# A change to a kernel

A Trainium2 kernel in Tile for eight cores. Each change is traced through the code before it is run; then its result is given, and at the end why.

## The reference

~~~python
import numpy as np
import jax
import jax.numpy as jnp
def _softmax(x, axis=-1):
    return jax.nn.softmax(x, axis=axis)
def _gelu(x):
    return jax.nn.gelu(x, approximate=True)
def _silu(x):
    return jax.nn.silu(x)
def _sigmoid(x):
    return jax.nn.sigmoid(x)
def _layernorm(x, axis=-1, eps=1e-05):
    m = jnp.mean(x, axis=axis, keepdims=True)
    v = jnp.var(x, axis=axis, keepdims=True)
    return (x - m) / jnp.sqrt(v + eps)
def _scatter_add(tgt, idx, src, axis=0):
    return tgt.at[idx].add(src)
def _segment_sum(src, seg, n):
    return jax.ops.segment_sum(src, seg, n)
kernel_name = 'mk_seq_preln_d1_jaxref_r2_fc97ed'
def setup_float32(seed: int=0):
    np.random.seed(seed)
    _w = jnp.asarray
    def _L0_attn_setup():
        import jax, jax.numpy as jnp
        import numpy as np
        EPS = 1e-08
        def unit_projection(x):
            f = jnp.fft.fft(x)
            f = f / (jnp.abs(f) + EPS)
            return jnp.fft.ifft(f).real
        def bind(a, b):
            return jnp.fft.ifft(jnp.fft.fft(a) * jnp.fft.fft(b)).real
        def unbind(s, a):
            return jnp.fft.ifft(jnp.fft.fft(s) * jnp.conj(jnp.fft.fft(a))).real
        key = jax.random.key(0)
        B, S, D = (4, 2048, 512)
        ks = jax.random.split(key, 7)
        scale = 1.0 / np.sqrt(D)
        x = jax.random.normal(ks[0], (B, S, D), dtype=jnp.float32)
        Wq = jax.random.uniform(ks[1], (D, D), jnp.float32, -scale, scale)
        bq = jax.random.uniform(ks[2], (D,), jnp.float32, -scale, scale)
        Wk = jax.random.uniform(ks[3], (D, D), jnp.float32, -scale, scale)
        bk = jax.random.uniform(ks[4], (D,), jnp.float32, -scale, scale)
        Wv = jax.random.uniform(ks[5], (D, D), jnp.float32, -scale, scale)
        bv = jax.random.uniform(ks[6], (D,), jnp.float32, -scale, scale)
        return {'x': x, 'Wq': Wq, 'bq': bq, 'Wk': Wk, 'bk': bk, 'Wv': Wv, 'bv': bv}
    _L0_attn_in = _L0_attn_setup()
    def _L0_ffn_setup():
        import jax, jax.numpy as jnp
        import numpy as np
        DIM = 512
        DEPTH = 7
        PAR = 8
        N_NODES = 2 ** (DEPTH + 1) - 1
        WIDTH = PAR * N_NODES
        key = jax.random.key(0)
        k1, k2, k3, k4 = jax.random.split(key, 4)
        init_k = float(np.sqrt(1.0 / DIM))
        init_k2 = float(np.sqrt(1.0 / ((DEPTH + 1) * PAR)))
        oldx = jax.random.normal(k1, (4, 1024, DIM), dtype=jnp.float32)
        W_in = jax.random.uniform(k2, (WIDTH, DIM), jnp.float32, -init_k, init_k)
        b_in = jax.random.uniform(k3, (WIDTH,), jnp.float32, -init_k, init_k)
        W_out = jax.random.uniform(k4, (DIM, WIDTH), jnp.float32, -init_k2, init_k2)
        return {'oldx': oldx, 'W_in': W_in, 'b_in': b_in, 'W_out': W_out}
    _L0_ffn_in = _L0_ffn_setup()
    _d = {'L0_attn_x': _L0_attn_in['x'], 'L0_attn_Wq': _L0_attn_in['Wq'], 'L0_attn_bq': _L0_attn_in['bq'], 'L0_attn_Wk': _L0_attn_in['Wk'], 'L0_attn_bk': _L0_attn_in['bk'], 'L0_attn_Wv': _L0_attn_in['Wv'], 'L0_attn_bv': _L0_attn_in['bv'], 'L0_ffn_W_in': _L0_ffn_in['W_in'], 'L0_ffn_b_in': _L0_ffn_in['b_in'], 'L0_ffn_W_out': _L0_ffn_in['W_out']}
    _x0 = _d['L0_attn_x']
    _d['L0_attn_x'] = jax.random.normal(jax.random.fold_in(jax.random.key(0), 1), (2, 4096, 512), dtype=_x0.dtype)
    del _x0
    return _d
def reference_float32(L0_attn_x, L0_attn_Wq, L0_attn_bq, L0_attn_Wk, L0_attn_bk, L0_attn_Wv, L0_attn_bv, L0_ffn_W_in, L0_ffn_b_in, L0_ffn_W_out):
    def _L0_attn_ref(x, Wq, bq, Wk, bk, Wv, bv):
        import jax, jax.numpy as jnp
        import numpy as np
        EPS = 1e-08
        def unit_projection(x):
            f = jnp.fft.fft(x)
            f = f / (jnp.abs(f) + EPS)
            return jnp.fft.ifft(f).real
        def bind(a, b):
            return jnp.fft.ifft(jnp.fft.fft(a) * jnp.fft.fft(b)).real
        def unbind(s, a):
            return jnp.fft.ifft(jnp.fft.fft(s) * jnp.conj(jnp.fft.fft(a))).real
        query = unit_projection(jnp.einsum('bsd,ed->bse', x, Wq) + bq)
        keys = unit_projection(jnp.einsum('bsd,ed->bse', x, Wk) + bk)
        values = unit_projection(jnp.einsum('bsd,ed->bse', x, Wv) + bv)
        x_k = bind(keys, values)
        s = jnp.cumsum(x_k, axis=1)
        out = unbind(s, query)
        return out
    def _L0_ffn_ref(oldx, W_in, b_in, W_out):
        import jax, jax.numpy as jnp
        import numpy as np
        DIM = 512
        DEPTH = 7
        PAR = 8
        N_NODES = 2 ** (DEPTH + 1) - 1
        WIDTH = PAR * N_NODES
        x = oldx.reshape(-1, DIM)
        B = x.shape[0]
        logits = x @ W_in.T + b_in
        decisions = (logits > 0).astype(jnp.int32).reshape(B, PAR, N_NODES)
        acts = jax.nn.silu(logits).reshape(B, PAR, N_NODES)
        current = jnp.zeros((B, PAR), dtype=jnp.int32)
        dmap = jax.nn.one_hot(current, N_NODES, dtype=acts.dtype)
        for d in range(DEPTH):
            cur_platform = 2 ** d - 1
            next_platform = 2 ** (d + 1) - 1
            moves = jnp.take_along_axis(decisions, current[..., None], axis=2)[..., 0]
            current = (current - cur_platform) * 2 + moves + next_platform
            dmap = dmap + jax.nn.one_hot(current, N_NODES, dtype=acts.dtype)
        masked = acts * jax.lax.stop_gradient(dmap)
        out = masked.reshape(B, WIDTH) @ W_out.T
        return out.reshape(oldx.shape)
    x = L0_attn_x
    x = x + _L0_attn_ref(_layernorm(x, axis=-1), L0_attn_Wq, L0_attn_bq, L0_attn_Wk, L0_attn_bk, L0_attn_Wv, L0_attn_bv)
    x = x + _L0_ffn_ref(_layernorm(x, axis=-1), L0_ffn_W_in, L0_ffn_b_in, L0_ffn_W_out)
    return x
_drawn_inputs = setup_float32
def setup_float32(seed=0):
    import zlib
    import numpy as np
    out = dict(_drawn_inputs(seed))
    spreads = {}
    factors = {'L0_ffn_b_in': 5.354}
    for name, (base, spread) in spreads.items():
        noise = np.random.default_rng([zlib.crc32(name.encode()), seed]).standard_normal(out[name].shape)
        drawn = base * np.exp(spread * noise) if base else spread * noise
        out[name] = jnp.asarray(drawn.astype(out[name].dtype))
    for name, factor in factors.items():
        out[name] = (out[name] * factor).astype(out[name].dtype)
    return out
def setup_inputs():
    return {k: jnp.asarray(v).astype(jnp.bfloat16) for k, v in setup_float32(0).items()}
def reference(**inputs):
    out = reference_float32(**{k: v.astype(jnp.float32) for k, v in inputs.items()})
    return jax.tree.map(lambda v: v.astype(jnp.bfloat16), out)
~~~

## The kernel

This version passes the check below. Parts that the changes do not touch are left out, as marked.

~~~python
import ml_dtypes
import numpy as np
import concourse.bass as bass
import concourse.tile as tile
from concourse import mybir
from concourse.libnrt import PhysicalAddress
from concourse.replica_groups import get_dma_mask_from_physical, logical_to_physical_core_id
BF = mybir.dt.bfloat16
HF = mybir.dt.float16
F32 = mybir.dt.float32
ALU = mybir.AluOpType
ACTF = mybir.ActivationFunctionType
# ... lines 13 to 15 left out
D = 512
# ... lines 17 to 20 left out
NG = 2
NJ = 4
NT = 8
# ... lines 24 to 71 left out
def _carry_tables():
    m = np.zeros((8, NG, 8, NJ, NT, 128))
    for pid in range(8):
        base = pid - pid % 4
        for g in range(NG):
            for j in range(NJ):
                for gg in range(g + 1):
                    for r in range(base, base + 4):
                        if gg < g or r < pid:
                            m[pid, gg, r, :, g * NJ + j, :] = 1
# ... lines 82 to 138 stand in the diff
    x_d = ins["L0_attn_x"]
    out_d = outs[0]
    fwd, inv = _dft_tables()
    anc_i, anc_l, r_i, r_l = _tree_tables()
    tri = np.triu(np.ones((128, 128)))
    onecol = np.zeros((128, NJ, NJ))
    for j in range(NJ):
        onecol[:, j, j] = 1
    small = np.concatenate([np.eye(128), tri, anc_i, anc_l, onecol.reshape(128, -1)], axis=1)
# ... lines 148 to 152 left out
    c_carry = nc.inline_tensor(_bf(_carry_tables()), name="c_carry")
    from contextlib import ExitStack
    with ExitStack() as st:
# ... lines 156 to 168 stand in the diff
        seq = nc.sync.snap(pid % 4)
        x_sb = [C([128, NJ, D], BF, f"x{g}") for g in range(NG)]
        wraw = {n: wpool.tile([128, 4, D], BF, name=f"wr{n}", tag="wr") for n in "kvq"}
        wfix = {n: wpool.tile([128, 4, D], HF, name=f"wf{n}", tag="wf") for n in "kvq"}
        wcol = {n: C([128, 4], F32, f"wc{n}") for n in "kvq"}
        bcol = {n: C([128, 4, 1], BF, f"bc{n}") for n in "kvq"}
        fw_sb = C([128, 2, D], HF, "fw")
        iv_sb = C([128, 4, D // 2], HF, "iv")
        idh_sb = C([128, 128], HF, "idh")
        sm_sb = C([128, 4 * 128 + NJ * NJ], BF, "sm")
        r_sb = C([128, 2], F32, "r")
# ... lines 180 to 213 left out
        anc_sb = [sm_sb[:, 256:384], sm_sb[:, 384:512]]
        one_sb = sm_sb[:, 512 : 512 + NJ * NJ].rearrange("p (j c) -> p j c", j=NJ)
        eps_ln = C([128, 1], F32, "eps_ln")
        nc.vector.memset(eps_ln[:], LN_EPS)
        eps_u = C([128, 1], F32, "eps_u")
        nc.vector.memset(eps_u[:], EPS)
        tiny = C([128, 1], F32, "tiny")
# ... lines 221 to 228 stand in the diff
        rs1 = [C([128, NJ], F32, f"rs1{g}") for g in range(NG)]
        xnT = [C([128, NJ, 4, 128], HF, f"xnT{g}") for g in range(NG)]
        kv = [C([128, NJ, D], HF, f"kv{g}") for g in range(NG)]
        qn = [C([128, NJ, D], HF, f"qn{g}") for g in range(NG)]
        tot = [C([NJ, D], HF, f"tot{g}") for g in range(NG)]
        tall = C([8 * NT, D], HF, "tall")
        wmine = C([128, 2048], BF, "wmine")
        wall = C([128, 8, 2048], BF, "wall")
        x2 = x_sb
        mv2 = [C([128, NJ, 2], F32, f"mv2{g}") for g in range(NG)]
        rs2 = [C([128, NJ], F32, f"rs2{g}") for g in range(NG)]
        xn2T = [C([128, 4, NJ * 128], BF, f"xn2T{g}") for g in range(NG)]
        msk = [C([128, 16, NJ * 128], BF, "msk0"), None]
        batches = [("", [])]
        sets = {"log": "natural_log_exp_and_others", "silu": "silu_and_others"}
        def after(ins_, other):
            tc.add_manual_dep(
                ins_.ins, other.ins.name,
                mybir.DependencyInfo(mybir.DependencyClass.NoSync, mybir.DependencyReason.DATA),
                reason="activation tables",
            )
        def act(kind, *a, **k):
            if batches[-1][0] != kind:
                load = nc.scalar.preload_act_table_set(sets[kind])
                for other in batches[-1][1]:
                    after(load, other)
                batches.append((kind, [load]))
            ins_ = nc.scalar.activation(*a, **k)
# ... lines 257 to 263 stand in the diff
        def transposes(tp, src):
            for k in range(4):
# ... lines 266 to 272 stand in the diff
                nc.gpsimd.tensor_tensor(wf[:, 2:4, D - 1 : D], bc[:, 0:2, :], bc[:, 2:4, :], ALU.subtract)
            def shift(k):
# ... lines 275 to 288 stand in the diff
                def mms(h=h, box=box):
                    pa = box["pa"] = psb.tile([128, 2, D], F32, name="pbig", tag="pbig")
                    for mm in range(2):
                        m = 2 * h + mm
                        for par in range(2):
                            for k in range(2):
                                nc.tensor.matmul(
                                    pa[:, mm, par * 256 : (par + 1) * 256],
                                    wf[:, 2 * par + k, m * 128 : (m + 1) * 128],
                                    fw_sb[:, k, par * 256 : (par + 1) * 256],
                                    start=(k == 0), stop=(k == 1),
                                )
                def evac(m, box=box):
                    nc.scalar.copy(
# ... lines 303 to 314 stand in the diff
                nc.vector.bn_stats(box["bs"][:], src)
            def ve():
# ... lines 317 to 351 stand in the diff
            def add(eng):
                q = box["sq"]
                eng.tensor_tensor(q[:, :, 1:256], q[:, :, 1:256], q[:, :, 257:512], ALU.add)
# ... lines 355 to 373 stand in the diff
                x = a()[:, im] if i == 1 else a()[:, rr]
                eng.tensor_tensor(box[f"t{i}"][:, 0:255], x, b()[:, im], ALU.mult)
            def first():
                box[key] = dst()
                tt(box[key][:, re], a()[:, re], b()[:, re], ALU.mult)
                tt(box[key][:, im], a()[:, im], b()[:, rr], ALU.mult)
            def second():
                d = box[key]
# ... lines 382 to 393 stand in the diff
                project(g, j, "k", pb[:, 0, :])
                project(g, j, "v", pb[:, 1, :])
            def raw():
                box["raw"] = ework.tile([128, 2, D], BF, name="raw2", tag="raw2")
                nc.scalar.copy(box["raw"][:], box["pb"][:])
# ... lines 399 to 422 stand in the diff
                nc.scalar.copy(box["raw"][:], box["pb"][:])
# ... lines 424 to 442 stand in the diff
                    inc = cc.remote_dma_broadcast_einops(
# ... lines 444 to 459 stand in the diff
                    else:
                        c = k - 4
# ... lines 462 to 468 stand in the diff
                        )
# ... lines 470 to 477 stand in the diff
                    inc = cc.remote_dma_broadcast_einops(
# ... lines 479 to 504 stand in the diff
                        start=(k < 2), stop=(k >= 2),
                    )
            def halves():
                u = box["u"] = ework.tile([128, D], HF, name="u", tag="u")
                eo = box["eo"]
                tt(u[:, 0:256], eo[:, 0:256], eo[:, 256:512], ALU.add)
                tt(u[:, 256:512], eo[:, 0:256], eo[:, 256:512], ALU.subtract)
            def norm():
                box["xn2"] = ework.tile([128, D], BF, name="xn2", tag="xn2")
                nc.vector.tensor_scalar(
# ... lines 515 to 542 stand in the diff
                    box["pb"] = psb.tile([128, 2, D], F32, name="pbig", tag="pbig")
                for k in range(4):
                    o = k * 256 + c * 128
                    nc.tensor.matmul(
                        box["pb"][:, c, :], wall[:, t, o : o + 128], xn2T[g][:, k, :], start=(k == 0), stop=(k == 3)
                    )
            def silu(c):
                if c == 0:
                    box["ac"] = work.tile([128, 2, D], BF, name="ac", tag="ac")
                act("silu", box["ac"][:, c, :], box["pb"][:, c, :], ACTF.Silu, bias=bi_sb[:, c, t : t + 1])
            def decide():
# ... lines 554 to 586 stand in the diff
                        wall[:, c // 2, 1024 + (c % 2) * 512 : 1024 + (c % 2 + 1) * 512],
                        start=(c == 0), stop=(c == 15),
# ... lines 589 to 597 stand in the diff
            pc = g * NJ + j
            if True:
                for arm in tc.SwitchCoreId([POOL, SP], n=128):
# ... lines 601 to 603 left out
                    mask = get_dma_mask_from_physical(arm.pa.phys, root)
                    cc.remote_dma(
                        gath[:, pc, rank, :], y, remote_sem=cc.sems[pc],
                        pid=pa.pnc, routing_id=pa.rid, dma_engine_mask=mask,
                    )
                    if rank == 0:
                        total = 0
                        for r in range(8):
                            src = logical_to_physical_core_id(arm.logical - rank + r, 0)
                            total += get_dma_mask_from_physical(src, root).bit_count()
# ... lines 614 to 632 stand in the diff
                one.fn()
        print("plan", max(a.end for a in att), max(f.end for f in f0), max(o.end for o in o0), [round(a.end, 1) for a in kvs + qs + att])
        early_st.close()
# ... lines 636 to 643 stand in the diff
                    send(0, j, gath, cc)
# ... lines 645 to 652 stand in the diff
~~~

## The check

Each version is built for the chip and then run in the instruction-level simulator with its race detector on. The run must end, and the outputs must be finite and agree with the reference within bounds. A version can fail by a data race, a semaphore race, a deadlock, NaN or inf, wrong values, a read of memory that it has not written, or a refusal by the build. The simulator fills memory that was never written with NaN and refuses most reads of bytes that still belong to an earlier tile. Tile gives a tile its slot at its first write; tiles of one tag take their slots in the order in which the code first writes them, while other ready work may be reordered; a deadlock over slots is found when the kernel is built.

## Change 1, to the kernel above

~~~diff
--- before.py
+++ after.py
@@ -82,57 +82,82 @@
                         elif r == pid:
                             m[pid, gg, r, :j, g * NJ + j, :] = 1
     return m.reshape(8, 8 * NT, NT, 128)
+RANKS = {
+    "fk": 90, "fv": 85, "fq": 30, "ex0": 60, "ex1": 20, "sw": 30, "f0": -100, "o0": -120,
+    **{f"ln{t}": 40 if t < 4 else 20 for t in range(8)},
+    **{f"kv{t}": 40 if t < 4 else 0 for t in range(8)},
+    **{f"q{t}": 30 if t < 4 else 0 for t in range(8)},
+    **{f"at{t}": 30 if t < 4 else 0 for t in range(8)},
+}
 class Step:
-    def __init__(self, eng, cost, fn, deps, take, give, rank, at):
+    def __init__(self, eng, cost, fn, deps, take, give, at, job):
         self.eng, self.cost, self.fn, self.deps = eng, cost, fn, deps
-        self.take, self.give, self.rank, self.at = take, give, rank, at
+        self.take, self.give, self.at, self.job = take, give, at, job
         self.start = self.end = None
 class Plan:
     LAG = 0.12
-    def __init__(self, slots):
+    SLACK = 0.1
+    def __init__(self, slots, ranks):
         self.steps = []
-        self.slots = {k: [0.0] * n for k, n in slots.items()}
-    def add(self, eng, cost, fn, deps=(), take=(), give=(), rank=0.0, at=0.0):
-        one = Step(eng, cost, fn, [d for d in deps if d is not None], take, give, rank, at)
+        self.slots = slots
+        self.ranks = ranks
+        self.job = ""
+    def add(self, eng, cost, fn, deps=(), take=(), give=(), at=0.0):
+        one = Step(eng, cost, fn, [d for d in deps if d is not None], take, give, at, self.job)
         self.steps.append(one)
         return one
     def order(self):
+        slots = {k: [0.0] * n for k, n in self.slots.items()}
         users = {id(one): [] for one in self.steps}
+        waits = {id(one): len(one.deps) for one in self.steps}
         for one in self.steps:
+            one.start = one.end = None
             for d in one.deps:
                 users[id(d)].append(one)
-        tail = {}
+        tail, prio, ready = {}, {}, {}
         for one in reversed(self.steps):
-            tail[id(one)] = one.cost + max([self.LAG + tail[id(u)] for u in users[id(one)]], default=0.0)
-        free = {}
-        left = list(self.steps)
+            i = id(one)
+            tail[i] = one.cost + max([self.LAG + tail[id(u)] for u in users[i]], default=0.0)
+            prio[i] = tail[i] + self.ranks.get(one.job, 0.0)
+            ready[i] = one.at
+        open_ = {}
+        for one in self.steps:
+            if not waits[id(one)]:
+                open_.setdefault(one.eng, []).append(one)
+        free, left = {}, len(self.steps)
         while left:
-            best = None
-            for one in left:
-                if any(d.end is None for d in one.deps):
+            pick = None
+            for eng, ones in open_.items():
+                now = free.get(eng, 0.0)
+                cands = []
+                for one in ones:
+                    t = max(ready[id(one)], now)
+                    for r in one.take:
+                        t = max(t, min(slots[r]) + self.LAG if slots[r] else 1e9)
+                    cands.append((t, -prio[id(one)], one))
+                if not cands:
                     continue
-                if any(not self.slots[r] for r in one.take):
-                    continue
-                ready = max(
-                    [one.at, free.get(one.eng, 0.0)]
-                    + [d.end + (self.LAG if d.eng != one.eng else 0.06) for d in one.deps]
-                    + [min(self.slots[r]) + self.LAG for r in one.take]
-                )
-                key = (round(ready, 2), -(tail[id(one)] + one.rank))
-                slot = best.get(one.eng) if best else None
-                if best is None:
-                    best = {}
-                if slot is None or key < slot[0]:
-                    best[one.eng] = (key, ready, one)
-            _, ready, one = min(best.values(), key=lambda b: b[0])
+                lim = min(c[0] for c in cands) + (self.SLACK if eng != "-" else 0.0)
+                c = min((c for c in cands if c[0] <= lim), key=lambda c: (c[1], c[0]))
+                if pick is None or c[0] < pick[0]:
+                    pick = c
+            t, _, one = pick
+            assert t < 1e8, "no slot"
             for r in one.take:
-                self.slots[r].remove(min(self.slots[r]))
-            one.start, one.end = ready, ready + one.cost
+                slots[r].remove(min(slots[r]))
+            one.start, one.end = t, t + one.cost
             if one.eng != "-":
                 free[one.eng] = one.end
             for r in one.give:
-                self.slots[r].append(one.end)
-            left.remove(one)
+                slots[r].append(one.end)
+            open_[one.eng].remove(one)
+            for u in users[id(one)]:
+                i = id(u)
+                ready[i] = max(ready[i], one.end + (self.LAG if u.eng != one.eng else 0.06))
+                waits[i] -= 1
+                if not waits[i]:
+                    open_.setdefault(u.eng, []).append(u)
+            left -= 1
         return sorted(self.steps, key=lambda one: (one.start, one.end))
 def kernel(tc, ins, outs):
     nc = tc.nc
@@ -156,13 +181,15 @@
         const = st.enter_context(tc.tile_pool(name="const", bufs=1))
         work = st.enter_context(tc.tile_pool(name="work", bufs=2))
         psb = st.enter_context(tc.tile_pool(name="psb", bufs=2, space=bass.MemoryType.PSUM))
-        ps1 = st.enter_context(tc.tile_pool(name="ps1", bufs=1, space=bass.MemoryType.PSUM))
+        ps1 = st.enter_context(tc.tile_pool(name="ps1", bufs=4, space=bass.MemoryType.PSUM))
+        def bank(shape, dt):
+            return ps1.tile(shape, dt, name="bank", tag="bank")
         early_st = ExitStack()
         early = early_st.enter_context(tc.tile_pool(name="early", bufs=1))
         ework = early_st.enter_context(tc.tile_pool(name="ework", bufs=3))
         wpool = early_st.enter_context(tc.tile_pool(name="wpool", bufs=2))
         EARLY = {"win", "wout", "fw", "iv", "wmine"} | {p + n for p in ("wr", "wf", "A") for n in "kvq"}
-        EARLY |= {"xn0", "xn1", "xn2"} | {p + str(g) for p in ("xnT", "kv", "qn") for g in range(NG)}
+        EARLY |= {"xn0", "xn1", "xn2", "xn3"} | {p + str(g) for p in ("xnT", "kv", "qn") for g in range(NG)}
         def C(shape, dt, name):
             return (early if name in EARLY else const).tile(shape, dt, name=name, tag=name)
         pid = nc.sync.partition_id()
@@ -221,8 +248,8 @@
         nc.vector.memset(tiny[:], TINY)
         expo = C([128, NJ], F32, "expo")
         nc.gpsimd.memset(expo[:], -0.5)
-        xns = [C([128, D], HF, f"xn{i}") for i in range(3)]
-        for i in range(3):
+        xns = [C([128, D], HF, f"xn{i}") for i in range(4)]
+        for i in range(4):
             nc.gpsimd.memset(xns[i][:, D - 1 : D], 1.0)
         A = {n: C([128, 4, D], HF, f"A{n}") for n in "kvq"}
         mv1 = [C([128, NJ, 2], F32, f"mv1{g}") for g in range(NG)]
@@ -257,7 +284,7 @@
             after(ins_, batches[-1][1][0])
             batches[-1][1].append(ins_)
             return ins_
-        plan = Plan({"pbig": 2, "pout": 2, "tp": 1, "pc": 1, "kv": 3, "q": 2, "att": 3, "xn0": 1, "xn1": 1, "xn2": 1, "ac": 2, "wr": 2})
+        plan = Plan({"pbig": 2, "bank": 4, "kv": 3, "q": 2, "att": 3, "xn0": 1, "xn1": 1, "xn2": 1, "xn3": 1, "ac": 2}, RANKS)
         P, S, V, G, N = "PE", "ACT", "DVE", "POOL", "-"
         tt = nc.vector.tensor_tensor
         re, im, rr = slice(0, NF), slice(NF, D), slice(1, 256)
@@ -266,7 +293,7 @@
                 nc.tensor.transpose(
                     tp[:, k, :], src[:, k * 128 : (k + 1) * 128], idh_sb[:] if src.dtype == HF else ident
                 )
-        def fold(n, at, rank):
+        def fold(n, at):
             w, wf, bc = wraw[n], wfix[n], bcol[n]
             def edge():
                 nc.gpsimd.tensor_tensor(wf[:, 0:2, D - 1 : D], bc[:, 0:2, :], bc[:, 2:4, :], ALU.add)
@@ -275,14 +302,14 @@
                 nc.vector.tensor_scalar(
                     wf[:, k, 0 : D - 1], wf[:, k, 0 : D - 1], wcol[n][:, k : k + 1], None, ALU.subtract
                 )
-            a = plan.add(V, 0.6, lambda: tt(wf[:, 0:2, :], w[:, 0:2, :], w[:, 2:4, :], ALU.add), rank=rank, at=at)
+            a = plan.add(V, 0.6, lambda: tt(wf[:, 0:2, :], w[:, 0:2, :], w[:, 2:4, :], ALU.add), at=at)
             a = plan.add(
-                V, 0.6, lambda: tt(wf[:, 2:4, :], w[:, 0:2, :], w[:, 2:4, :], ALU.subtract), [a], rank=rank, at=at
-            )
-            a = plan.add(V, 0.07, lambda: nc.vector.tensor_copy(wcol[n][:], wf[:, :, D - 1]), [a], rank=rank)
-            b = plan.add(G, 0.3, edge, [a], rank=rank)
+                V, 0.6, lambda: tt(wf[:, 2:4, :], w[:, 0:2, :], w[:, 2:4, :], ALU.subtract), [a], at=at
+            )
+            a = plan.add(V, 0.07, lambda: nc.vector.tensor_copy(wcol[n][:], wf[:, :, D - 1]), [a])
+            b = plan.add(G, 0.3, edge, [a])
             for k in range(4):
-                a = plan.add(V, 0.26, lambda k=k: shift(k), [a], rank=rank)
+                a = plan.add(V, 0.26, lambda k=k: shift(k), [a])
             done = []
             for h in range(2):
                 box = {}
@@ -303,12 +330,12 @@
                         A[n][:, m, :].rearrange("p (r q c) -> p q r c", r=2, q=2),
                         box["pa"][:, m % 2, :].rearrange("p (q r c) -> p q r c", q=2, r=2),
                     )
-                c = plan.add(P, 1.6, mms, [a, b], ["pbig"], rank=rank)
-                c = plan.add(S, 0.48, lambda m=2 * h, evac=evac: evac(m), [c], rank=rank)
-                c = plan.add(S, 0.48, lambda m=2 * h + 1, evac=evac: evac(m), [c], give=["pbig"], rank=rank)
+                c = plan.add(P, 1.6, mms, [a, b], ["pbig"])
+                c = plan.add(S, 0.48, lambda m=2 * h, evac=evac: evac(m), [c])
+                c = plan.add(S, 0.48, lambda m=2 * h + 1, evac=evac: evac(m), [c], give=["pbig"])
                 done.append(c)
             return done
-        def stats(src, mv, rs, j, deps, rank, at=0.0):
+        def stats(src, mv, rs, j, deps, at=0.0):
             box = {}
             def bn():
                 box["bs"] = work.tile([128, 6], F32, name="bs", tag="bs", bufs=8)
@@ -317,35 +344,35 @@
                 nc.vector.bn_aggr(mv[:, j, :], box["bs"][:])
                 box["ve"] = work.tile([128, 1], F32, name="ve", tag="ve", bufs=8)
                 nc.vector.tensor_scalar(box["ve"][:], mv[:, j, 1:2], LN_EPS, None, ALU.add)
-            a = plan.add(V, 0.6, bn, deps, rank=rank, at=at)
-            a = plan.add(V, 0.2, ve, [a], rank=rank)
+            a = plan.add(V, 0.6, bn, deps, at=at)
+            a = plan.add(V, 0.2, ve, [a])
             return plan.add(
                 G, 0.4, lambda: nc.gpsimd.tensor_tensor(rs[:, j : j + 1], box["ve"][:], expo[:, 0:1], ALU.pow),
-                [a], rank=rank,
-            )
-        def ln1(g, j, at, rank):
-            a = stats(x_sb[g][:, j, :], mv1[g], rs1[g], j, [], rank, at)
+                [a],
+            )
+        def ln1(g, j, at):
+            a = stats(x_sb[g][:, j, :], mv1[g], rs1[g], j, [], at)
             box = {}
             def norm():
-                xn = xns[j % 3]
+                xn = xns[(g * NJ + j) % 4]
                 nc.vector.tensor_scalar(
                     xn[:, 0 : D - 1], x_sb[g][:, j, 0 : D - 1], mv1[g][:, j, 0:1], rs1[g][:, j : j + 1],
                     ALU.subtract, ALU.mult,
                 )
             def flip():
-                box["tp"] = ps1.tile([128, 4, 128], HF, name="tp", tag="tp")
-                transposes(box["tp"], xns[j % 3])
-            a = plan.add(V, 0.35, norm, [a], [f"xn{j % 3}"], rank=rank)
-            a = plan.add(P, 0.35, flip, [a], ["tp"], [f"xn{j % 3}"], rank=rank)
+                box["bank"] = bank([128, 4, 128], HF)
+                transposes(box["bank"], xns[(g * NJ + j) % 4])
+            a = plan.add(V, 0.35, norm, [a], [f"xn{(g * NJ + j) % 4}"])
+            a = plan.add(P, 0.35, flip, [a], ["bank"], [f"xn{(g * NJ + j) % 4}"])
             if j % 2:
-                return plan.add(S, 0.48, lambda: nc.scalar.copy(xnT[g][:, j], box["tp"][:]), [a], (), ["tp"], rank=rank)
+                return plan.add(S, 0.48, lambda: nc.scalar.copy(xnT[g][:, j], box["bank"][:]), [a], (), ["bank"])
             return plan.add(
-                V, 0.33, lambda: nc.vector.tensor_copy(xnT[g][:, j], box["tp"][:]), [a], (), ["tp"], rank=rank
+                V, 0.33, lambda: nc.vector.tensor_copy(xnT[g][:, j], box["bank"][:]), [a], (), ["bank"]
             )
         def project(g, j, n, dst):
             for k in range(4):
                 nc.tensor.matmul(dst, xnT[g][:, j, k, :], A[n][:, k, :], start=(k == 0), stop=(k == 3))
-        def magnitudes(box, n, a, rank):
+        def magnitudes(box, n, a):
             def sq():
                 box["sq"] = ework.tile([128, n, D], BF, name=f"sq{n}", tag=f"sq{n}")
                 tt(box["sq"][:], box["raw"][:], box["raw"][:], ALU.mult)
@@ -355,19 +382,19 @@
             def ln():
                 box["v"] = ework.tile([128, n, 258], F32, name=f"amp{n}", tag=f"amp{n}")[:, :, 0:NF]
                 act("log", box["v"], box["sq"][:, :, 0:NF], ACTF.Ln, bias=tiny[:])
-            a = plan.add(V, 0.6 if n == 2 else 0.34, sq, [a], rank=rank)
+            a = plan.add(V, 0.6 if n == 2 else 0.34, sq, [a])
             if n == 2:
-                a = plan.add(V, 0.34, lambda: add(nc.vector), [a], rank=rank)
+                a = plan.add(V, 0.34, lambda: add(nc.vector), [a])
             else:
-                a = plan.add(G, 0.6, lambda: add(nc.gpsimd), [a], rank=rank)
+                a = plan.add(G, 0.6, lambda: add(nc.gpsimd), [a])
             c = 0.62 if n == 2 else 0.31
-            a = plan.add(S, c, ln, [a], rank=rank)
-            a = plan.add(S, c - 0.05, lambda: act("log", box["v"], box["v"], ACTF.Exp, scale=0.5), [a], rank=rank)
-            return plan.add(S, c, lambda: act("log", box["v"], box["v"], ACTF.Ln, bias=eps_u[:]), [a], rank=rank)
+            a = plan.add(S, c, ln, [a])
+            a = plan.add(S, c - 0.05, lambda: act("log", box["v"], box["v"], ACTF.Exp, scale=0.5), [a])
+            return plan.add(S, c, lambda: act("log", box["v"], box["v"], ACTF.Ln, bias=eps_u[:]), [a])
         def rescale(dst, src, r):
             tt(dst[:, 0:NF], src[:, 0:NF], r[:, 0:NF], ALU.mult)
             tt(dst[:, NF:D], src[:, NF:D], r[:, 1:256], ALU.mult)
-        def cplx(box, dst, a, b, conj, dt, key, deps, rank, pool):
+        def cplx(box, dst, a, b, conj, dt, key, deps, pool):
             def t(i):
                 box[f"t{i}"] = ework.tile([128, 256], dt, name=f"t{i}{key}", tag=f"t{i}{key}")
                 eng = nc.gpsimd if pool[i - 1] else nc.vector
@@ -382,12 +409,12 @@
                 tt(d[:, rr], d[:, rr], box["t1"][:, 0:255], ALU.add if conj else ALU.subtract)
                 tt(d[:, im], d[:, im], box["t2"][:, 0:255], ALU.subtract if conj else ALU.add)
             m = [
-                plan.add(G if pool[i] else V, 0.65 if pool[i] else 0.2, lambda i=i: t(i + 1), deps, rank=rank)
+                plan.add(G if pool[i] else V, 0.65 if pool[i] else 0.2, lambda i=i: t(i + 1), deps)
                 for i in range(2)
             ]
-            m.append(plan.add(V, 0.4, first, deps, rank=rank))
-            return plan.add(V, 0.4, second, m, rank=rank)
-        def keys_values(g, j, deps, rank):
+            m.append(plan.add(V, 0.4, first, deps))
+            return plan.add(V, 0.4, second, m)
+        def keys_values(g, j, deps):
             box = {}
             def mms():
                 pb = box["pb"] = psb.tile([128, 2, D], F32, name="pbig", tag="pbig")
@@ -399,24 +426,24 @@
             def rec():
                 box["r"] = ework.tile([128, 258], BF, name="rec2", tag="rec2")
                 act("log", box["r"][:, 0:NF], box["v"][:, 0], ACTF.Exp, scale=-1.0)
-            a = plan.add(P, 2.2, mms, deps, ["kv", "pbig"], rank=rank)
-            raw_ = plan.add(S, 0.9, raw, [a], (), ["pbig"], rank=rank)
-            a = magnitudes(box, 2, raw_, rank)
+            a = plan.add(P, 2.2, mms, deps, ["kv", "pbig"])
+            raw_ = plan.add(S, 0.9, raw, [a], (), ["pbig"])
+            a = magnitudes(box, 2, raw_)
             a = plan.add(
                 G, 0.7,
                 lambda: nc.gpsimd.tensor_tensor(box["v"][:, 0], box["v"][:, 0], box["v"][:, 1], ALU.add),
-                [a], rank=rank,
-            )
-            a = plan.add(S, 0.31, rec, [a], rank=rank)
+                [a],
+            )
+            a = plan.add(S, 0.31, rec, [a])
             b = cplx(
                 box, lambda: ework.tile([128, D], BF, name="prod", tag="prod"), lambda: box["raw"][:, 0],
-                lambda: box["raw"][:, 1], False, BF, "k", [raw_], rank, (True, True),
-            )
-            return plan.add(V, 0.4, lambda: rescale(kv[g][:, j], box["k"], box["r"]), [a, b], (), ["kv"], rank=rank)
-        def queries(g, j, deps, rank):
+                lambda: box["raw"][:, 1], False, BF, "k", [raw_], (True, True),
+            )
+            return plan.add(V, 0.4, lambda: rescale(kv[g][:, j], box["k"], box["r"]), [a, b], (), ["kv"])
+        def queries(g, j, deps):
             box = {}
             def mms():
-                box["pb"] = psb.tile([128, 1, D], F32, name="pout", tag="pout")
+                box["pb"] = bank([128, 1, D], F32)
                 project(g, j, "q", box["pb"][:, 0])
             def raw():
                 box["raw"] = ework.tile([128, 1, D], BF, name="raw1", tag="raw1", bufs=2)
@@ -424,19 +451,19 @@
             def rec():
                 box["r"] = ework.tile([128, 258], BF, name="rec1", tag="rec1", bufs=2)
                 act("log", box["r"][:, 0:NF], box["v"][:, 0], ACTF.Exp, scale=-1.0)
-            a = plan.add(P, 1.1, mms, deps, ["q", "pout"], rank=rank)
-            a = plan.add(S, 0.48, raw, [a], (), ["pout"], rank=rank)
-            a = magnitudes(box, 1, a, rank)
-            a = plan.add(S, 0.28, rec, [a], rank=rank)
+            a = plan.add(P, 1.1, mms, deps, ["q", "bank"])
+            a = plan.add(S, 0.48, raw, [a], (), ["bank"])
+            a = magnitudes(box, 1, a)
+            a = plan.add(S, 0.28, rec, [a])
             return plan.add(
-                V, 0.4, lambda: rescale(qn[g][:, j], box["raw"][:, 0], box["r"]), [a], (), ["q"], rank=rank
-            )
-        def exchange(g, deps, rank):
+                V, 0.4, lambda: rescale(qn[g][:, j], box["raw"][:, 0], box["r"]), [a], (), ["q"]
+            )
+        def exchange(g, deps):
             box = {}
             dst = tall[32 * g : 32 * (g + 1), :]
             def mms(j):
                 if j == 0:
-                    box["pt"] = psb.tile([NJ, D], F32, name="pout", tag="pout")
+                    box["pt"] = bank([NJ, D], F32)
                 nc.tensor.matmul(box["pt"][:], one_sb[:, j, :], kv[g][:, j, :], start=(j == 0), stop=(j == NJ - 1))
             def send():
                 with tc.collective(replica_groups=GROUP, shared_outs=[dst], sems=1) as cc:
@@ -444,16 +471,16 @@
                         dst, tot[g][:], remote_sem=cc.sems[0], repeat="R p c -> S (R p) c"
                     )
                     cc.wait_inc(cc.sems[0], inc, acquire=[dst])
-            a = plan.add(P, 1.1, lambda: [mms(j) for j in range(NJ)], deps, ["pout"], rank=rank)
-            a = plan.add(V, 0.6, lambda: nc.vector.tensor_copy(tot[g][:], box["pt"][:]), [a], (), ["pout"], rank=rank)
-            a = plan.add(N, 0.5, send, [a], rank=rank)
-            return plan.add(N, 4.0, lambda: None, [a], rank=rank)
-        def share_weights(at, deps, rank):
+            a = plan.add(P, 1.1, lambda: [mms(j) for j in range(NJ)], deps, ["bank"])
+            a = plan.add(V, 0.6, lambda: nc.vector.tensor_copy(tot[g][:], box["pt"][:]), [a], (), ["bank"])
+            a = plan.add(N, 0.5, send, [a])
+            return plan.add(N, 4.0, lambda: None, [a])
+        def share_weights(at, deps):
             prev, done = list(deps), []
             for k in range(6):
                 box = {}
                 def flip(k=k, box=box):
-                    tp = box["tp"] = ps1.tile([128, 4, 128], BF, name="tp", tag="tp")
+                    tp = box["bank"] = bank([128, 4, 128], BF)
                     if k < 4:
                         for c in range(2):
                             nc.tensor.transpose(tp[:, c, :], win_sb[:, c, k * 128 : (k + 1) * 128], ident)
@@ -462,7 +489,7 @@
                         for i in range(4):
                             nc.tensor.transpose(tp[:, i, :], wout_sb[:, i, c * 127 : c * 127 + 128], ident)
                 def evac(k=k, box=box):
-                    tp = box["tp"]
+                    tp = box["bank"]
                     if k < 4:
                         nc.vector.tensor_copy(
                             wmine[:, k * 256 : (k + 1) * 256], tp[:, 0:2, :].rearrange("p c n -> p (c n)")
@@ -470,8 +497,8 @@
                     else:
                         o = 1024 + (k - 4) * 512
                         nc.vector.tensor_copy(wmine[:, o : o + 512], tp[:].rearrange("p k e -> p (k e)"))
-                a = plan.add(P, 0.2 if k < 4 else 0.35, flip, prev, ["tp"], rank=rank, at=at)
-                a = plan.add(V, 0.2 if k < 4 else 0.33, evac, [a], (), ["tp"], rank=rank)
+                a = plan.add(P, 0.2 if k < 4 else 0.35, flip, prev, ["bank"], at=at)
+                a = plan.add(V, 0.2 if k < 4 else 0.33, evac, [a], (), ["bank"])
                 done.append(a)
             def send():
                 with tc.collective(replica_groups=GROUP, shared_outs=[wall[:]], sems=1) as cc:
@@ -479,26 +506,26 @@
                         wall[:], wmine[:], remote_sem=cc.sems[0], repeat="R p c -> S p R c"
                     )
                     cc.wait_inc(cc.sems[0], inc, acquire=[wall[:]])
-            a = plan.add(N, 0.5, send, done, rank=rank)
-            return plan.add(N, 14.0, lambda: None, [a], rank=rank)
-        def attend(g, j, deps, rank):
+            a = plan.add(N, 0.5, send, done)
+            return plan.add(N, 14.0, lambda: None, [a])
+        def attend(g, j, deps):
             box = {}
             n = 32 * (g + 1)
             def tri():
-                po = box["po"] = psb.tile([128, D], F32, name="pout", tag="pout")
+                po = box["po"] = bank([128, D], F32)
                 nc.tensor.matmul(po[:], tri_sb, kv[g][:, j, :], start=True, stop=False)
                 nc.tensor.matmul(po[:], carry_sb[0:n, g * NJ + j, :], tall[0:n, :], start=False, stop=True)
             def copy(dst, src, eng=nc.scalar.copy):
                 box[dst] = ework.tile([128, D], HF, name=dst, tag=dst)
                 nc.scalar.copy(box[dst][:], box[src][:])
             def flip():
-                box["tp"] = ps1.tile([128, 4, 128], HF, name="tp", tag="tp")
-                transposes(box["tp"], box["a"])
+                box["bank"] = bank([128, 4, 128], HF)
+                transposes(box["bank"], box["a"])
             def flipped():
                 box["pT"] = ework.tile([128, 4, 128], HF, name="pT", tag="pT")
-                nc.scalar.copy(box["pT"][:], box["tp"][:])
+                nc.scalar.copy(box["pT"][:], box["bank"][:])
             def ifft():
-                po = box["po"] = psb.tile([128, D], F32, name="pout", tag="pout")
+                po = box["po"] = bank([128, D], F32)
                 for k in (0, 2, 1, 3):
                     nc.tensor.matmul(
                         po[:, (k % 2) * 256 : (k % 2 + 1) * 256], box["pT"][:, k, :], iv_sb[:, k, :],
@@ -515,28 +542,28 @@
                     box["xn2"][:], x2[g][:, j, :], mv2[g][:, j, 0:1], rs2[g][:, j : j + 1], ALU.subtract, ALU.mult
                 )
             def flip2():
-                box["tp"] = ps1.tile([128, 4, 128], BF, name="tp", tag="tp")
-                transposes(box["tp"], box["xn2"])
-            a = plan.add(P, 0.55, tri, deps, ["att", "pout"], rank=rank)
-            a = plan.add(S, 0.48, lambda: copy("s", "po"), [a], (), ["pout"], rank=rank)
+                box["bank"] = bank([128, 4, 128], BF)
+                transposes(box["bank"], box["xn2"])
+            a = plan.add(P, 0.55, tri, deps, ["att", "bank"])
+            a = plan.add(S, 0.48, lambda: copy("s", "po"), [a], (), ["bank"])
             a = cplx(
                 box, lambda: ework.tile([128, D], HF, name="p", tag="p"), lambda: box["s"],
-                lambda: qn[g][:, j], True, HF, "a", [a], rank, (False, False),
-            )
-            a = plan.add(P, 0.35, flip, [a], ["tp"], rank=rank)
-            a = plan.add(S, 0.48, flipped, [a], (), ["tp"], rank=rank)
-            a = plan.add(P, 0.6, ifft, [a], ["pout"], rank=rank)
-            a = plan.add(S, 0.48, lambda: copy("eo", "po"), [a], (), ["pout"], rank=rank)
-            a = plan.add(V, 0.4, halves, [a], rank=rank)
-            a = plan.add(V, 0.33, lambda: tt(x2[g][:, j, :], box["u"][:], x_sb[g][:, j, :], ALU.add), [a], rank=rank)
-            a = stats(x2[g][:, j, :], mv2[g], rs2[g], j, [a], rank)
-            a = plan.add(V, 0.33, norm, [a], rank=rank)
-            a = plan.add(P, 0.35, flip2, [a], ["tp"], ["att"], rank=rank)
+                lambda: qn[g][:, j], True, HF, "a", [a], (False, False),
+            )
+            a = plan.add(P, 0.35, flip, [a], ["bank"])
+            a = plan.add(S, 0.48, flipped, [a], (), ["bank"])
+            a = plan.add(P, 0.6, ifft, [a], ["bank"])
+            a = plan.add(S, 0.48, lambda: copy("eo", "po"), [a], (), ["bank"])
+            a = plan.add(V, 0.4, halves, [a])
+            a = plan.add(V, 0.33, lambda: tt(x2[g][:, j, :], box["u"][:], x_sb[g][:, j, :], ALU.add), [a])
+            a = stats(x2[g][:, j, :], mv2[g], rs2[g], j, [a])
+            a = plan.add(V, 0.33, norm, [a])
+            a = plan.add(P, 0.35, flip2, [a], ["bank"], ["att"])
             return plan.add(
-                S, 0.48, lambda: nc.scalar.copy(xn2T[g][:, :, j * 128 : (j + 1) * 128], box["tp"][:]),
-                [a], (), ["tp"], rank=rank,
-            )
-        def ffn_in(g, t, deps, tables, rank):
+                S, 0.48, lambda: nc.scalar.copy(xn2T[g][:, :, j * 128 : (j + 1) * 128], box["bank"][:]),
+                [a], (), ["bank"],
+            )
+        def ffn_in(g, t, deps, tables):
             box = {}
             def mms(c):
                 if c == 0:
@@ -554,33 +581,29 @@
                 box["dec"] = work.tile([128, D], BF, name="dec", tag="dec")
                 nc.vector.tensor_scalar(box["dec"][:], box["ac"][:, 0, :], 0.0, None, ALU.is_gt)
             def count(c):
-                if g:
-                    tag = "tp" if c else "pc"
-                else:
-                    tag = "pc"
-                box["pc"] = ps1.tile([128, D], F32, name="pc", tag=tag)
-                nc.tensor.matmul(box["pc"][:], anc_sb[c], box["dec"][:], start=True, stop=True)
+                box["bank"] = bank([128, D], F32)
+                nc.tensor.matmul(box["bank"][:], anc_sb[c], box["dec"][:], start=True, stop=True)
             def mask(c):
                 nc.vector.scalar_tensor_tensor(
-                    msk[g][:, 2 * t + c, :], box["pc"][:], r_sb[:, c : c + 1], box["ac"][:, c, :],
+                    msk[g][:, 2 * t + c, :], box["bank"][:], r_sb[:, c : c + 1], box["ac"][:, c, :],
                     ALU.is_equal, ALU.mult,
                 )
             add = plan.add
-            m0 = add(P, 1.06, lambda: mms(0), deps, ["pbig", "ac"], rank=rank)
-            s0 = add(S, 0.57, lambda: silu(0), [m0] + tables, rank=rank)
-            m1 = add(P, 1.06, lambda: mms(1), [m0], rank=rank)
-            s1 = add(S, 0.57, lambda: silu(1), [m1, s0], (), ["pbig"], rank=rank)
-            d = add(V, 0.2, decide, [s0], rank=rank)
-            a = add(P, 0.27, lambda: count(0), [d], ["pc"], rank=rank)
-            a = add(V, 0.67, lambda: mask(0), [a], (), ["pc"], rank=rank)
-            a = add(P, 0.27, lambda: count(1), [d, a], ["pc"], rank=rank)
-            return add(V, 0.67, lambda: mask(1), [a, s1], (), ["pc", "ac"], rank=rank)
+            m0 = add(P, 1.06, lambda: mms(0), deps, ["pbig", "ac"])
+            s0 = add(S, 0.57, lambda: silu(0), [m0] + tables)
+            m1 = add(P, 1.06, lambda: mms(1), [m0])
+            s1 = add(S, 0.57, lambda: silu(1), [m1, s0], (), ["pbig"])
+            d = add(V, 0.2, decide, [s0])
+            a = add(P, 0.27, lambda: count(0), [d], ["bank"])
+            a = add(V, 0.67, lambda: mask(0), [a], (), ["bank"])
+            a = add(P, 0.27, lambda: count(1), [d, a], ["bank"])
+            return add(V, 0.67, lambda: mask(1), [a, s1], (), ["bank", "ac"])
         out_v = out_d[:, :, :].rearrange("b (g c j p) e -> g j p b c e", g=NG, c=4, j=NJ, p=128)
-        def ffn_out(g, j, deps, rank):
+        def ffn_out(g, j, deps):
             box = {}
             def mms(h):
                 if h == 0:
-                    box["po"] = psb.tile([128, D], F32, name="pout", tag="pout")
+                    box["po"] = bank([128, D], F32)
                 for c in range(4 * h, 4 * h + 4):
                     nc.tensor.matmul(
                         box["po"][:], msk[g][:, c, j * 128 : (j + 1) * 128],
@@ -589,9 +612,9 @@
                     )
             a = None
             for h in range(4):
-                a = plan.add(P, 1.06, lambda h=h: mms(h), [a] + (deps if h == 0 else []), ["pout"] if h == 0 else [], rank=rank)
+                a = plan.add(P, 1.06, lambda h=h: mms(h), [a] + (deps if h == 0 else []), ["bank"] if h == 0 else [])
             return plan.add(
-                V, 0.6, lambda: tt(x2[g][:, j, :], box["po"][:], x2[g][:, j, :], ALU.add), [a], (), ["pout"], rank=rank
+                V, 0.6, lambda: tt(x2[g][:, j, :], box["po"][:], x2[g][:, j, :], ALU.add), [a], (), ["bank"]
             )
         def send(g, j, gath, cc):
             y = x2[g][:, j, :]
@@ -614,19 +637,26 @@
                         cc.wait_inc(cc.sems[pc], total, acquire=[gath[:, pc, :, :]])
                         for b in range(2):
                             nc.sync.dma_start(out_v[g, j, :, b], gath[:, pc, 4 * b : 4 * b + 4, :])
-        fk = fold("k", 4.6, 90)
-        lns = [ln1(t // NJ, t % NJ, (7.1, 7.1, 8.0, 8.0, 9.6, 9.6, 10.4, 10.4)[t], 40 if t < NJ else 20) for t in range(NT)]
-        fv = fold("v", 6.5, 85)
-        kvs = [keys_values(t // NJ, t % NJ, [lns[t]] + fk + fv, 40 if t < NJ else 0) for t in range(NT)]
-        ex0 = exchange(0, kvs[0:NJ], 60)
-        fq = fold("q", 14.0, 30)
-        wts = share_weights(16.5, [ex0.deps[0]], 30)
-        qs = [queries(t // NJ, t % NJ, [lns[t]] + fq, 30 if t < NJ else 0) for t in range(NT)]
-        ex1 = exchange(1, kvs[NJ:] + [wts.deps[0]], 20)
-        att = [attend(t // NJ, t % NJ, [(ex0, ex1)[t // NJ], qs[t]] + kvs[t : t + 1], 30 if t < NJ else 0) for t in range(NT)]
+        ats = (7.1, 7.1, 8.0, 8.0, 9.6, 9.6, 10.4, 10.4)
+        def job(name, fn, *a):
+            plan.job = name
+            return fn(*a)
+        fk = job("fk", fold, "k", 4.6)
+        lns = [job(f"ln{t}", ln1, t // NJ, t % NJ, ats[t]) for t in range(NT)]
+        fv = job("fv", fold, "v", 6.5)
+        kvs = [job(f"kv{t}", keys_values, t // NJ, t % NJ, [lns[t]] + fk + fv) for t in range(NT)]
+        ex0 = job("ex0", exchange, 0, kvs[0:NJ])
+        fq = job("fq", fold, "q", 14.0)
+        wts = job("sw", share_weights, 16.5, [ex0.deps[0]])
+        qs = [job(f"q{t}", queries, t // NJ, t % NJ, [lns[t]] + fq) for t in range(NT)]
+        ex1 = job("ex1", exchange, 1, kvs[NJ:] + [wts.deps[0]])
+        att = [
+            job(f"at{t}", attend, t // NJ, t % NJ, [(ex0, ex1)[t // NJ], qs[t], kvs[t]]) for t in range(NT)
+        ]
+        plan.job = "tables"
         tables = plan.add(S, 1.28, lambda: None, qs + kvs)
-        f0 = [ffn_in(0, t, att[0:NJ] + [wts], [tables], -100) for t in range(8)]
-        o0 = [ffn_out(0, j, f0, -120) for j in range(NJ)]
+        f0 = [job("f0", ffn_in, 0, t, att[0:NJ] + [wts], [tables]) for t in range(8)]
+        o0 = [job("o0", ffn_out, 0, j, f0) for j in range(NJ)]
         order = plan.order()
         with tc.manual_schedule(engines={mybir.EngineType.PE, mybir.EngineType.Activation, mybir.EngineType.DVE, mybir.EngineType.Pool}):
             for one in order:
@@ -636,8 +666,8 @@
         with tc.tile_pool(name="late", bufs=1, reuse_waits="tile") as late:
             msk[1] = late.tile([128, 16, NJ * 128], BF, name="msk1", tag="msk1")
             gath = late.tile([128, NG * NJ, 8, D], BF, name="gath", tag="gath")
-            plan = Plan({"pbig": 2, "pout": 2, "pc": 2, "ac": 2})
-            f1 = [ffn_in(1, t, [], [], 0) for t in range(8)]
+            plan = Plan({"pbig": 2, "bank": 4, "ac": 2}, RANKS)
+            f1 = [ffn_in(1, t, [], []) for t in range(8)]
             order = plan.order()
             with tc.collective(replica_groups=GROUP, shared_outs=[gath[:]], sems=NG * NJ) as cc:
                 for j in range(NJ):
@@ -645,8 +675,8 @@
                 for one in order:
                     one.fn()
                 for j in range(NJ):
-                    plan = Plan({"pout": 2})
-                    ffn_out(1, j, [], 0)
+                    plan = Plan({"bank": 4}, RANKS)
+                    ffn_out(1, j, [])
                     for one in plan.order():
                         one.fn()
                     send(1, j, gath, cc)
~~~

### Trace

1. Hunks in order.
- `RANKS`, `Step`, `Plan`: ranks move to a table keyed by job name; `order()` becomes a per-engine list scheduler with `SLACK`.
- Pools: `ps1` goes from `bufs=1` to `bufs=4`, with helper `bank` and one tag "bank"; "xn3" joins `EARLY`.
- `xns`: four tiles, four memsets of column 511.
- `plan` slots: "pbig" 2, "bank" 4, "xn3" added; "pout", "tp", "pc", "wr" dropped.
- `fold`, `stats`, `ln1`, `magnitudes`, `cplx`: rank argument removed; `ln1` indexes `(g * NJ + j) % 4`.
- `queries`, `exchange`, `share_weights`, `attend`, `ffn_in`, `ffn_out`: PSUM tiles come from `bank`.
- Driver: `job(name, fn, *a)`; the late plans use "bank" 4.

2. PSUM space. "pbig" is `[128, 2, D]` F32, 4096 bytes, two banks; two slots give four banks. "bank" holds at most 512 F32, 2048 bytes; four slots give four banks. Previously: 4 + 2 (pout) + 1 (tp) + 1 (pc) = 8. Now: 4 + 4 = 8. `psb` keeps no other tag in the printed code. The PSUM page of the Trainium skill gives 8 banks of 2 KiB, so the space is exactly filled.

3. Mixed shapes under one tag: `[128,4,128]` HF and BF (1024 bytes), `[128,1,512]` F32, `[4,512]` F32, `[128,512]` F32. Each fits one bank, and two live tiles never share one. No new engine reads a bank: evacuations remain `nc.scalar.copy`, `nc.vector.tensor_copy`, `tt` or `scalar_tensor_tensor`. No `nc.gpsimd` call takes `box["bank"]`. Closed.

4. Accumulation bits when a bank passes from a 16-bit transpose to a matmul group. Every group opens with `start=True`: `tri` with `start=True`, `project` with `start=(k == 0)`, `count` with both flags, `exchange` with `start=(j == 0)`, `ffn_out` with `start=(c == 0)`. In `ifft` the order is 0, 2, 1, 3: k=0 starts columns 0–255, k=2 ends them, then k=1 clears the bank's bits and overwrites columns 256–511, and k=3 adds there. The first group is finished by then and its data stays. `ffn_out` spreads its group over four steps, and other PE steps may fall between them; those write other slots, so nothing clears its bits.

5. Does any `box["bank"]` get overwritten before its reader is emitted? In `ffn_in`, `count(1)` depends on `[d, a]` with `a` being `mask(0)`, so `mask(0)` has taken the first tile. In `attend`, `flip` and `flip2` share the key; `flipped` is on the chain between them, and `po` has its own key. `share_weights` makes a fresh `box` per k, bound as a default argument. Closed.

6. The scheduler by hand. `waits` counts dependencies, and `users` gets one entry per dependency, so a step opens exactly once. First trip: the open steps are the first tt of each fold (at 4.6, 6.5, 14.0) and the eight `bn` steps (7.1 and later), all on DVE; t = 4.6 is smallest and fk's tt is picked, ending at 5.2. Its second tt becomes ready at 5.26. Middle: around 7.0 fk's shifts carry rank 90 against 85 for fv, so they win within the 0.1 slack. A step with no slot gets t = 1e9 and lies outside `lim` while another candidate of its engine has its slots. Last: `left` reaches 0. The `min` keys compare numbers only, never `Step` objects.

7. Is the emitted order legal? A user starts at least 0.06 after its dependency ends, and costs are positive, so sorting by start keeps dependencies first. A taker starts at or after `min(slots[r]) + LAG`, where that value is the giver's `end`; the giver therefore starts earlier and is emitted earlier. At each first write of "bank" at most three other tiles have unreleased readers still to be emitted.

8. Could slots deadlock in the planner (`assert t < 1e8`)? A "bank" holder needs no further slot before giving it back: its next step is an evacuation, or PE steps in `ffn_out` that take nothing. "pbig" in `ffn_in` is returned at `silu(1)`, which needs only m1 and s0. "ac" is returned after two bank uses. "att" holders wait only for banks. No cycle arises.

9. Could Tile deadlock if tile i of a tag had to wait for tile i−4? The long holder is `ffn_out`. It depends on all of f0 and has rank −120; `at4`–`at7` have rank 0, so attend work goes first whenever ready. The language describes allocation from a free pool, and step 7 leaves one free. A small doubt remains about overlap of o0 with late attends.

10. Unplanned or smaller tags. `raw1` and `rec1` have two buffers, bounded by "q" 2. The `ework` tags of keys and attend have three, bounded by "kv" 3 and "att" 3; `rescale` gives "kv" only after both branches, and `flip2`, the last read of `xn2`, gives "att". `bs` and `ve` have eight; all eight ln1 uses fit together, and at0 runs only after ln0–3 are consumed. `dec` has two and is bounded by "ac".

11. "wr" leaves the slots, but no printed step took it. "wf" has two slots: fold q's first write at 14.0 needs fold k's matmuls emitted. fk starts at 4.6 with rank 90; its DVE steps take about 2.5 µs, then two 1.6 µs matmul steps, ending near 11. The giver precedes.

12. `xn3`: tile t and t+4 share one buffer. Slot "xn{t%4}" is taken by `norm` and returned by `flip`. `norm` writes columns 0–510; column 511 is written by the memset over `range(4)`. All 512 columns are written before the transpose.

13. SBUF growth is 1024 bytes. Printed tiles: const about 72,600; work 6,656; early 53,248 with xn3, taking win and wout as 2,048 each; `wpool` 16,384; `ework` 54,048 + 3,136. Sum about 206,072 against about 208 KiB usable by the SBUF page. About 6.8 KB remains. Declarations in left-out lines cannot be added.

14. Collectives. `wts` depends on `ex0.deps[0]`, the ex0 send; `ex1` depends on `wts.deps[0]`. Send order ex0, weights, ex1 is kept, on every core alike. `attend` still follows ex0 or ex1. Semaphore lines are untouched.

15. Activation tables: `tables` depends on all qs and kvs, and silu(0) on `tables`, so every "log" call is emitted before the first "silu". Every call matches its shortened signature, `ffn_in(1, t, [], [])` and `ffn_out(1, j, [])` included. The late jobs have name "", rank 0 by `get`.

16. Weighing: no fault was found. The riskiest access is a first write into the shared "bank" tag between transposes, projections and output sums; `t = max(t, min(slots[r]) + self.LAG if slots[r] else 1e9)` puts it after a release. Remaining risks are a slot deadlock and unseen SBUF space. The forecast is a pass.

Verdict before the run: it passes the check (chance of passing: 83 in 100).

### Result

The version passed the check.

## Why change 1 passed

A near version gave wrong values:

~~~text
AssertionError: relative error 8.157839e-01 > 2e-2
assert 0.815783863041843 < 0.02
~~~

From that version to this one:

~~~diff
--- before.py
+++ after.py
@@ -285,5 +285,5 @@
             batches[-1][1].append(ins_)
             return ins_
-        plan = Plan({"pbig": 2, "bank": 4, "kv": 3, "q": 2, "att": 3, "xn": 4, "ac": 2}, RANKS)
+        plan = Plan({"pbig": 2, "bank": 4, "kv": 3, "q": 2, "att": 3, "xn0": 1, "xn1": 1, "xn2": 1, "xn3": 1, "ac": 2}, RANKS)
         P, S, V, G, N = "PE", "ACT", "DVE", "POOL", "-"
         tt = nc.vector.tensor_tensor
@@ -355,5 +355,5 @@
             box = {}
             def norm():
-                xn = box["xn"] = xns[(g * NJ + j) % 4]
+                xn = xns[(g * NJ + j) % 4]
                 nc.vector.tensor_scalar(
                     xn[:, 0 : D - 1], x_sb[g][:, j, 0 : D - 1], mv1[g][:, j, 0:1], rs1[g][:, j : j + 1],
@@ -362,7 +362,7 @@
             def flip():
                 box["bank"] = bank([128, 4, 128], HF)
-                transposes(box["bank"], xns[j % 3])
-            a = plan.add(V, 0.35, norm, [a], ["xn"])
-            a = plan.add(P, 0.35, flip, [a], ["bank"], ["xn"])
+                transposes(box["bank"], xns[(g * NJ + j) % 4])
+            a = plan.add(V, 0.35, norm, [a], [f"xn{(g * NJ + j) % 4}"])
+            a = plan.add(P, 0.35, flip, [a], ["bank"], [f"xn{(g * NJ + j) % 4}"])
             if j % 2:
                 return plan.add(S, 0.48, lambda: nc.scalar.copy(xnT[g][:, j], box["bank"][:]), [a], (), ["bank"])
~~~

The place where this change could most easily have broken is the rotation of the four `xns` tiles between the writer and the reader in `ln1`. `norm` writes `xn = xns[(g * NJ + j) % 4]`, and `flip` reads `transposes(box["bank"], xns[(g * NJ + j) % 4])`: the same index, so tile t is transposed from the buffer that its own `norm` filled. The slot names `f"xn{(g * NJ + j) % 4}"` hold exactly that buffer from `norm` to `flip`, so of two tiles that share a buffer the plan cannot emit the `norm` of one between the `norm` and the `flip` of the other.

The near version wrote by `% 4` but still read `xns[j % 3]`. For j = 3 in either group `norm` fills `xns[3]` while `flip` transposes `xns[0]`, which holds another tile's normalised rows. All the bytes were written, so values stay finite, and Tile orders the accesses it sees, so no race is reported: the message is only a relative error of 0.8158 against 0.02. The near version also counted one pool, `"xn": 4`, which does not name the buffer that is freed. That it could free a different buffer than the next `norm` takes is a possible second fault, which the run does not separate; the `j % 3` read is enough by itself for wrong values.

The rule, that reader and writer must name the same buffer, comes from the code.

On a chip. No chip run of this version is shown, and a pass in the simulator leaves that open.

The trace in hindsight. The forecast was right. Step 12 reached the deciding place, with "Slot "xn{t%4}" is taken by `norm` and returned by `flip`", but it checked slot and columns without quoting the read index in `flip`. Step 11 holds: the two `wf` slots make fold k the giver, and its DVE steps recount to 0.6 + 0.6 + 0.07 + 4 × 0.26 = 2.31 µs plus gaps. Step 8 is false in "No cycle arises". `silu(0)` of `f0` waits for `tables`, `tables` waits for all of `kvs`, and `kvs[4]` to `kvs[7]` take "pbig", while `f0` depends only on `att[0:NJ]` and `wts`. Two `ffn_in` jobs that held both "pbig" slots before those `kvs` had taken theirs would end in `assert t < 1e8`. The start times and ranks keep that order away, and the pass shows that the assert did not fire. Step 13 rested partly on a guess: "taking win and wout as 2,048 each" belongs to left-out lines. The pass settles the slot-order doubt of step 9 and the space doubt of step 13.

To carry over. When a change widens a hand-rotated buffer ring, check that the writer's index, the reader's index and the planner's slot name all use the new modulus.
